# A change to a kernel

A Trainium2 kernel in raw Bass. Each change is traced through the code before it is run; then its result is given, and at the end why.

## The inputs

The reference program's inputs, by name, type and shape:

~~~text
L0_attn_x: float32 [4, 1024, 256]
L0_attn_w_attn: float32 [768, 256]
L0_attn_w_proj: float32 [256, 256]
L0_ffn_gate_w: float32 [8, 256]
L0_ffn_gate_b: float32 [8]
L0_ffn_expert_bias: float32 [8]
L0_ffn_w1: float32 [8, 256, 1024]
L0_ffn_b1: float32 [8, 1024]
L0_ffn_w2: float32 [8, 1024, 256]
L0_ffn_b2: float32 [8, 256]
~~~

## The kernel

This version passes the check below. Parts that the changes do not touch are left out, as marked.

~~~python
from contextlib import ExitStack
import concourse.bass as bass
from concourse import mybir
F32 = mybir.dt.float32
F16 = mybir.dt.float16
BF16 = mybir.dt.bfloat16
I32 = mybir.dt.int32
ALU = mybir.AluOpType
ACT = mybir.ActivationFunctionType
X_AX = mybir.AxisListType.X
B, T, D = 4, 1024, 256
NT = B * T
NC = NT // 128
CPB = T // 128
H = 16
E = 8
# ... lines 17 to 24 left out
C_ID, C_MASK, C_ME, C_MH, C_ONE, C_WT, C_SL, C_T, C_N = (0, 128, 256, 258, 266, 274, 282, 321, 322)
# ... lines 26 to 28 left out
        self.sem, self.n = sem, 0
    def up(self):
        self.n += 1
        return self.sem
def on(c):
    return 0 <= c < NC
# ... lines 35 to 38 left out
def program(nc, x, wall, wp, gb, eb, w1, b1, w2, b2, cst, cst2, tri, out):
    ctx = ExitStack()
    with ctx:
        def sb(name, shape, dt):
            return ctx.enter_context(nc.sbuf_tensor(name, shape, dt))
        def sem(name):
            return ctx.enter_context(nc.semaphore(name))
        PS = [ctx.enter_context(nc.psum_tensor(f"ps{i}", [128, 512], F32)) for i in range(8)]
        W = sb("W", [128, E * 8192], F16)
        ST = sb("ST", [128, 4096], F32)
        CT = sb("CT", [128, C_N], F32)
        XR = [sb(f"XR{i}", [128, 512], F32) for i in range(R)]
        xT = [sb(f"xT{i}", [128, 512], F16) for i in range(2)]
        WA = sb("WA", [128, 2, 2, 776], F16)
        AR = sb("AR", [128, 8960], F32)
        L = sb("L", [128, NC, E], F32)
        GBE = sb("GBE", [128, 2, E], F32)
        st6 = sb("st6", [128, 6], F32)
        mv = sb("mv", [128, 4, 2], F32)
        rsn = sb("rsn", [128, 2, 4, 2], F32)
        nv = sb("nv", [128, 4], F32)
        nr = sb("nr", [128, 2], F32)
        DN = sb("DN", [128, 16], F32)
        tri16 = sb("tri16", [128, 128], BF16)
        one16 = sb("one16", [128, 128], BF16)
        id16 = sb("id16", [128, 128], F16)
        B1 = sb("B1", [128, E, 8], F32)
# ... lines 66 to 72 stand in the diff
        EB = sb("EB", [128, E], F32)
        EH = sb("EH", [128, E], I32)
        SC = sb("SC", [128, E, 2], I32)
# ... lines 76 to 83 stand in the diff
        def cc(a, n, p=128):
            return CT[0:p, a:a + n]
# ... lines 86 to 93 stand in the diff
        Y32 = ar(6144, 256)
        YT2 = ar(6400, 256)
        XN = ar(6656, 256)
        V32 = [ar(6912 + 512 * i, 512).rearrange("p (h e) -> p h e", h=16) for i in range(2)]
        T32 = ar(7936, 512).rearrange("p (g h e) -> p g h e", g=2, h=8)
        WPF = ar(8448, 512).rearrange("p (k n) -> p k n", k=2)
        X16 = [t[:, 0:256].bitcast(F16) for t in XR]
# ... lines 101 to 113 stand in the diff
        R1 = VA[:, 0:256].rearrange("p (c e) -> p c e", e=E)
        R2 = VA[:, 256:512].rearrange("p (c e) -> p c e", e=E)
        O32 = VA[:, 512:768].rearrange("p (c e) -> p c e", e=E)
        TT = VA[:, 768:1032].rearrange("p (e c) -> p e c", e=E)
        PI = VA[:, 1032:1296].rearrange("p (e c) -> p e c", e=E)
        M1 = VA[:, 1296:1328]
        M2 = VA[:, 1328:1360]
        SLI = VA[:, 1360:1392].bitcast(I32)
        PLI = VA[:, 1392:1424].bitcast(I32)
        POSI = VA[:, 1424:1456].bitcast(I32)
        NSI = VA[:, 1456:1464].bitcast(I32)
# ... lines 125 to 130 left out
        EQS = VA[:, 0:624].bitcast(F16).rearrange("p (c s) -> p c s", c=32)
# ... lines 132 to 135 left out
        AO = [t[:, :].bitcast(F16).rearrange("p (c n) -> p c n", c=8) for t in XR[0:4]]
        wt = cc(C_WT, 8)
        NG = 4
        XG = [ar(i * 512, 512) for i in range(NG)]
        B2 = ar(2048, 2048)
        OUT = [ar(4096 + i * 256, 256) for i in range(3)]
        RB = [ar(4864 + i * 256, 256) for i in range(3)]
        es, es8, ids = (ar(6656 + i * NS, NS, I32) for i in range(3))
        XT16 = [ar(6144 + i * 256, 256, F16) for i in range(2)]
        H32 = [ST[:, i * 512:(i + 1) * 512] for i in range(2)]
        HH = [ST[:, 2048 + i * 256:2304 + i * 256].bitcast(F16) for i in range(4)]
        HL2 = [ST[:, 3072 + i * 256:3328 + i * 256].bitcast(F16) for i in range(4)]
        PT = PS[6][:, 0:256].bitcast(F16)
# ... lines 149 to 160 left out
        def weights(n):
            ex, i, q = n // 8, n % 8 // 4, n % 4
            src = staged(n, 1)
            if i == 0:
                o = ex * 8192 + q * 512
                return src, W[:, o:o + 512], W[:, o + 2048:o + 2560]
            o = ex * 8192 + 4096 + q * 1024
# ... lines 168 to 178 left out
            sem(n) for n in ("d_wall", "d_wp", "d_cst", "d_tri", "d_small", "d_cst2", "d_b2"))
        d_wm = [sem(f"d_wm{i}") for i in range(4)]
        d_ws = [sem(f"d_ws{i}") for i in range(4)]
        d_gat = [sem(f"d_gat{i}") for i in range(NG)]
        d_sca = [sem(f"d_sca{i}") for i in range(3)]
# ... lines 184 to 194 stand in the diff
            sem(n) for n in ("v_o16", "t_cnt", "v_es", "v_bo", "v_ao", "t_ids", "v_ids", "p_xg0"))
        v_rb, t_tx, a_tx, v_out, t_g2 = (sem(f"f_{n}") for n in ("rb", "ptx", "tx", "out", "g2"))
        t_g1, v_h, a_hh, v_hl, t_hd = (sem(f"f_{n}") for n in ("g1", "h", "hh", "hl", "hd"))
        dv, po = Count(sem("dv")), Count(sem("po"))
        def sync(e):
# ... lines 200 to 228 left out
            for p in range(NC + 5):
                c = p - 5
                if on(c):
                    e.wait_ge(S["res"], c + 1)
# ... lines 233 to 239 left out
                if on(c) and c + R < NC:
                    load_x(c + R)
                if p == NC:
                    e.wait_ge(v_wmx, NW)
                    e.dma_start(LC, cst2).then_inc(d_cst2, 16)
            e.dma_start(B2, b2).then_inc(d_b2, 16)
# ... lines 246 to 252 stand in the diff
            def xt(c):
                e.wait_ge(S["xl"], c + 1)
# ... lines 255 to 263 stand in the diff
            def x_part(c, l, k):
                return xT[c % 2][:, l * 256 + k * 128:l * 256 + (k + 1) * 128]
            def qk(c):
                e.wait_ge(S["xTc"], c + 1)
                if c == 0:
                    e.wait_ge(v_wa, 1)
                if c >= 1:
                    e.wait_ge(S["kt"], c)
# ... lines 272 to 275 left out
                            n += 1
                            a = e.matmul(PS[0][:, j * 128:(j + 1) * 128], WA[:, wl, k, j * 128:(j + 1) * 128],
                                         x_part(c, xl_, k), start=(n == 1), stop=(n == 6))
                a.then_inc(S["qk"], 1)
            def vg(c):
                if c >= 1:
                    e.wait_ge(S["lg"], c)
                    e.wait_ge(S["vh"], c)
                n = 0
                for k in range(2):
                    for xl_, wl in ((0, 0), (0, 1), (1, 0)):
                        n += 1
                        a = e.matmul(PS[1][:, 0:264], x_part(c, xl_, k), WA[:, wl, k, 512:776],
                                     start=(n == 1), stop=(n == 6))
                a.then_inc(S["vg"], 1)
            def ktr(c):
                e.wait_ge(S["phi"], c + 1)
# ... lines 293 to 317 stand in the diff
                e.wait_ge(S["t32"], n_state(c - 1))
                for g in range(2):
                    for i in range(2):
                        j = 2 * g + i
                        a = e.matmul(PS[5][:, j * 128:(j + 1) * 128], T32[:, g, 4 * i:4 * i + 4, :],
                                     QK[c % 2][:, g * 128:(g + 1) * 128], start=False, stop=True,
                                     skip_group_check=True)
                a.then_inc(S["in"], 1)
            def pv(c, i):
                e.wait_ge(s_[2 * i], c + 1)
                e.wait_ge(s_[2 * i + 1], c + 1)
                if i == 0:
                    e.wait_ge(S["vh"], c + 1)
                    if c >= 1:
                        e.wait_ge(S["y1"], c)
                for g in range(2):
                    for t in range(2):
                        for o in range(2):
                            j, b = 2 * g + i, 2 * t + o
                            a = e.matmul(PS[5][32 * b:32 * b + 32, j * 128:(j + 1) * 128],
                                         V32[c % 2][:, 8 * g + 4 * i + b, :],
                                         S32[2 * i + t][:, (2 * g + o) * 128:(2 * g + o + 1) * 128],
                                         start=(j == 0), stop=True, skip_group_check=True)
                a.then_inc(pv_[i], 1)
            def st(c):
                if c % CPB == CPB - 1:
                    return
                e.wait_ge(S["kt"], c + 1)
                e.wait_ge(S["vh"], c + 1)
                if n_state(c) > 1:
                    e.wait_ge(S["t32"], n_state(c) - 1)
                for g in range(2):
                    a = e.matmul(PS[6][:, g * 136:(g + 1) * 136], KT32[c % 2][:, g * 128:(g + 1) * 128],
                                 V32[c % 2][:, 8 * g:8 * g + 8, 0:17], start=(c % CPB == 0 and g == 0),
                                 stop=True, skip_group_check=True)
                a.then_inc(S["st"], 1)
            def yt1(c):
# ... lines 355 to 360 stand in the diff
                    a = e.transpose(PS[2][:, j * 128:(j + 1) * 128], YT1[:, j * 128:(j + 1) * 128], ID32)
                a.then_inc(S["yt1"], 1)
            def yt2(c):
                e.wait_ge(S["y"], c + 1)
                for k in range(2):
                    a = e.transpose(PS[2][:, k * 128:(k + 1) * 128], Y32[:, k * 128:(k + 1) * 128], ID32)
                a.then_inc(S["yt2"], 1)
            def pr(c):
                e.wait_ge(S["y2"], c + 1)
                if c == 0:
                    e.wait_ge(d_wp, 16)
                for k in range(2):
                    a = e.matmul(PS[2][:, 256:512], YT2[:, k * 128:(k + 1) * 128], WPF[:, k, :],
                                 start=(k == 0), stop=(k == 1))
                a.then_inc(S["pr"], 1)
            def counts():
                e.wait_ge(S["kt"], NC)
                e.wait_ge(p_tri, 1)
                e.wait_ge(v_o16, 2)
                e.matmul(PS[0][:, 0:256], tri16[:, :], O16, start=True, stop=True)
                e.wait_ge(p_one16, 1)
                e.matmul(PS[0][:, 256:512], one16[:, :], O16, start=True, stop=True).then_inc(t_cnt, 1)
            def mx(p):
                if p % 4 or not 1 <= p // 4 <= E:
# ... lines 385 to 414 stand in the diff
                    yt2(p - 4)
# ... lines 416 to 425 stand in the diff
                    counts()
                if p == 1:
                    e.wait_ge(v_bm, 1)
                    e.transpose(PBX, BM[:, :], ID32).then_inc(t_bmx, 1)
                if p == 2:
                    e.wait_ge(v_bmd, 1)
                    e.matmul(PBA, ONF[0:8, :], BMD[:, 0:8], start=True, stop=True).then_inc(t_bma, 1)
            e.wait_ge(v_bo, 1)
            for c in range(NC):
                if c % 8 == 0:
                    e.wait_ge(v_ao, c // 8 + 1)
                a = e.matmul(PS[1][:, 0:NS], AO[c // 8][:, c % 8, :], BO[:, c, :], start=(c == 0), stop=(c == NC - 1))
            a.then_inc(t_ids, 1)
            def tx(s):
                e.wait_ge(d_gat[s % NG], 16 * (s // NG + 1))
                if s >= 1:
                    e.wait_ge(a_tx, s)
                x16 = XG[s % NG][:, 0:256].bitcast(F16)
                for i in range(4):
                    a = e.transpose(PT[:, i * 128:(i + 1) * 128], x16[:, i * 128:(i + 1) * 128], id16[:, :])
                a.then_inc(t_tx, 1)
# ... lines 447 to 450 left out
            def g1(s, f):
# ... lines 452 to 458 left out
                for k in range(2):
                    for wl, xl in ((0, 0), (0, 1), (1, 0)):
                        n += 1
                        off = wl * 2048 + k * 1024 + f * 128
                        a = e.matmul(dst, W[:, off:off + 57472][:, bass.ds(at[s], 128)],
                                     XT16[s % 2][:, xl * 256 + k * 128:xl * 256 + (k + 1) * 128],
# ... lines 465 to 467 left out
            def g2(s, f):
                h, fs = 2 * s + f // 4, slice(f % 4 * 128, f % 4 * 128 + 128)
# ... lines 470 to 473 left out
                off = 4096 + f * 512
                for src, w in ((HH, 512), (HL2, 256)):
                    a = e.matmul(PS[4 + s % 2][:, 0:w], src[h % 4][:, fs], W[:, off:off + 57344 + w][:, bass.ds(at[s], w)],
                                 start=(f == 0 and w == 512), stop=(f == 7), skip_group_check=True)
                if f == 3:
# ... lines 479 to 487 stand in the diff
                    g1(s, f)
                    if f == 2 and s + 1 < NS:
                        tx(s + 1)
                    if f == 4 and s + 1 < NS:
                        expert(s + 1)
                if t >= LAG:
                    g2((t - LAG) // 8, (t - LAG) % 8)
        def vector(e):
            e.wait_ge(d_wall, 16)
            e.tensor_tensor(SQ, WF, WF, ALU.mult).then_inc(v_sq, 1)
            def na(c):
# ... lines 499 to 506 left out
                if c >= 4:
                    e.wait_ge(S["nn"], c // 2 - 1)
                e.tensor_scalar(r_[:, 1], mv[:, c % 4 - 1:c % 4 + 1, 1], 1e-5, None, ALU.add).then_inc(dv.up(), 1)
                e.wait_ge(dv.sem, dv.n)
                e.tensor_scalar(r_[:, 2].bitcast(I32), r_[:, 1].bitcast(I32), 1, None,
                                ALU.logical_shift_right).then_inc(dv.up(), 1)
                e.wait_ge(dv.sem, dv.n)
                e.tensor_scalar(r_[:, 0].bitcast(I32), r_[:, 2].bitcast(I32), -1.0, float(0x5f3759df),
                                ALU.mult, ALU.add).then_inc(S["na"], 1)
            def nb(c):
                e.wait_ge(S["nn"], c // 2 + 1)
                if c >= 1:
                    e.wait_ge(S["xl"], c)
                e.tensor_scalar(XN, XR[c % R][:, 256:512], mv[:, c % 4, 0:1],
                                rsn[:, c // 2 % 2, 0, c % 2:c % 2 + 1],
                                ALU.subtract, ALU.mult).then_inc(S["nb"], 1)
# ... lines 523 to 530 stand in the diff
            e.tensor_scalar(ni[:, 0:1], nv[:, 2:3].bitcast(I32), 23, None, ALU.logical_shift_right).then_inc(dv.up(), 1)
            e.wait_ge(dv.sem, dv.n)
            e.tensor_scalar(ni[:, 0:1], ni[:, 0:1], 20, 240, ALU.max, ALU.min).then_inc(dv.up(), 1)
            e.wait_ge(dv.sem, dv.n)
            e.tensor_scalar(ni[:, 0:1], ni[:, 0:1], 1.0, None, ALU.add).then_inc(dv.up(), 1)
# ... lines 536 to 547 stand in the diff
            e.wait_ge(a_wa, 1)
            e.scalar_tensor_tensor(WA[:, 1, :, :], WF, sv(0), WA[:, 0, :, :], ALU.mult, ALU.subtract).then_inc(v_wa, 1)
            e.wait_ge(d_small, 48)
            e.tensor_reduce(BM[:, :], B1[:, :, :], X_AX, ALU.max, apply_absolute_value=True).then_inc(v_bm, 1)
            def largest_b1():
                e.wait_ge(t_bmx, 1)
                e.tensor_reduce(BMD[:, 8:9], PBX, X_AX, ALU.max).then_inc(dv.up(), 1)
                e.wait_ge(dv.sem, dv.n)
                e.tensor_scalar(BMD[:, 0:8], cc(C_ID, 8, 8), BMD[:, 8:9], None, ALU.mult).then_inc(v_bmd, 1)
            def exponent_b1():
                e.wait_ge(t_bma, 1)
                e.tensor_scalar(EB[:, :], PBA, 2.0 ** -47, 2.0 ** 113, ALU.max, ALU.min).then_inc(v_eb1, 1)
                e.wait_ge(v_eb1, 1)
                e.tensor_scalar(EB[:, :].bitcast(I32), EB[:, :].bitcast(I32), EXP, None,
                                ALU.bitwise_and).then_inc(dv.up(), 1)
                e.wait_ge(dv.sem, dv.n)
                e.tensor_scalar(EB[:, :].bitcast(I32), EB[:, :].bitcast(I32), float(1 << 23), None,
                                ALU.add).then_inc(dv.up(), 1)
                e.wait_ge(dv.sem, dv.n)
# ... lines 567 to 585 stand in the diff
                e.wait_ge(S["st"], n_state(c))
                if n_inter(c) > 0:
                    e.wait_ge(S["in"], n_inter(c))
                e.tensor_tensor(T32[:, :, :, 0:17], PS[6][:, 0:272].rearrange("p (g h e) -> p g h e", g=2, h=8),
                                mh, ALU.mult).then_inc(S["t32"], 1)
            def y(c):
# ... lines 592 to 594 left out
                e.tensor_scalar(d, o[:, :, 16:17], 1e-6, None, ALU.add).then_inc(dv.up(), 1)
# ... lines 596 to 600 left out
                e.tensor_tensor(Y32.rearrange("p (h e) -> p h e", h=16), o[:, :, 0:16],
                                d.broadcast_to((128, 16, 16)), ALU.mult).then_inc(S["y"], 1)
            def res(c):
                xb = XR[c % R]
                e.wait_ge(S["pr"], c + 1)
                e.tensor_tensor(xb[:, 256:512], PS[2][:, 256:512], xb[:, 256:512], ALU.add).then_inc(S["res"], 1)
            def w_max(n):
                if n >= NW:
                    return
                ex = n // 8
                e.wait_ge(d_wm[n % 4], 16 * (n // 4 + 1))
                e.tensor_reduce(MX8[:, n % 8 // 4, n % 4:n % 4 + 1], staged(n, 0), X_AX, ALU.max,
                                apply_absolute_value=True).then_inc(v_wmx, 1)
                if n % 8 == 7:
                    e.wait_ge(v_wmx, n + 1)
                    e.tensor_reduce(MX[:, ex, :], MX8[:, :, :], X_AX, ALU.max).then_inc(v_mx, 1)
            def largest(p):
# ... lines 618 to 624 stand in the diff
                ex = p // 4 - 1
                m = PMA
                e.wait_ge(t_mxa, ex + 1)
                e.tensor_scalar(m, PMA, 2.0 ** -47, 2.0 ** 113, ALU.max, ALU.min).then_inc(v_sc, 1)
                e.wait_ge(v_sc, 3 * ex + 1)
                e.tensor_scalar(m.bitcast(I32), m.bitcast(I32), EXP, None, ALU.bitwise_and).then_inc(v_sc, 1)
                e.wait_ge(v_sc, 3 * ex + 2)
                e.tensor_scalar(SC[:, ex, :], m.bitcast(I32), -1.0, 268.0 * 2 ** 23,
                                ALU.mult, ALU.add).then_inc(v_sc, 1)
            def scales_ffn():
                m, u = EM[:, :, :].bitcast(I32), float(1 << 23)
                e.wait_ge(v_sc, 3 * E)
                e.tensor_scalar(m, SC[:, :, :], -1.0, 268 * u, ALU.mult, ALU.add).then_inc(dv.up(), 1)
                e.wait_ge(dv.sem, dv.n)
                e.scalar_tensor_tensor(EH[:, :], m[:, :, 0], 9 * u, EB[:, :].bitcast(I32),
                                       ALU.add, ALU.max).then_inc(dv.up(), 1)
                e.wait_ge(dv.sem, dv.n)
                e.tensor_scalar(SB[:, :], EH[:, :], -1.0, 268 * u, ALU.mult, ALU.add)
                e.scalar_tensor_tensor(TAs[:, :, 0], m[:, :, 0], 117 * u, EH[:, :], ALU.add, ALU.subtract)
                e.scalar_tensor_tensor(TAs[:, :, 1], m[:, :, 1], -155 * u, EH[:, :], ALU.add,
                                       ALU.add).then_inc(dv.up(), 1)
                e.wait_ge(dv.sem, dv.n)
                e.tensor_scalar(TAs[:, :, :], TAs[:, :, :], u, 254 * u, ALU.max, ALU.min)
                e.tensor_tensor(B1S[:, :].rearrange("p (x f) -> p x f", x=E), B1[:, :, :],
                                SB[:, :].bitcast(F32).rearrange("p (x o) -> p x o", o=1).broadcast_to((128, E, 8)),
                                ALU.mult).then_inc(v_ffn, 1)
            def pick(c0, c1):
# ... lines 652 to 656 left out
                e.wait_ge(S["lg"], c1)
                e.tensor_tensor(r2, L[:, c0:c1, :], bm(GBE[:, 0, :], n), ALU.add).then_inc(dv.up(), 1)
                e.wait_ge(dv.sem, dv.n)
                e.tensor_tensor(r1, r2, bm(GBE[:, 1, :], n), ALU.add).then_inc(dv.up(), 1)
                e.wait_ge(dv.sem, dv.n)
                e.tensor_reduce(m1, r1, X_AX, ALU.max).then_inc(dv.up(), 1)
# ... lines 663 to 665 left out
                e.tensor_tensor(r2, r2, w, ALU.mult).then_inc(dv.up(), 1)
                e.wait_ge(dv.sem, dv.n)
                e.tensor_reduce(m2, r2, X_AX, ALU.max).then_inc(dv.up(), 1)
# ... lines 669 to 672 left out
            def bases():
                e.wait_ge(t_cnt, 1)
                e.tensor_copy(TT[:, :, 1:NC + 1],
# ... lines 676 to 678 left out
                e.tensor_tensor_scan(VA[:, 1032:1296], LC[:, D_RST:D_RST + 264], VA[:, 768:1032], 0.0,
                                     ALU.mult, ALU.add).then_inc(dv.up(), 1)
                e.wait_ge(dv.sem, dv.n)
                e.tensor_scalar(NSI, PI[:, :, NC], 127.0, None, ALU.add).then_inc(dv.up(), 1)
# ... lines 683 to 687 left out
                e.tensor_tensor_scan(CSF, cc(C_ONE, 8), NSF, 0.0, ALU.mult, ALU.add).then_inc(dv.up(), 1)
                e.wait_ge(dv.sem, dv.n)
                e.tensor_tensor(BAS, CSF, NSF, ALU.subtract).then_inc(dv.up(), 1)
                e.wait_ge(dv.sem, dv.n)
                e.tensor_scalar(BAS, BAS, 128.0, None, ALU.mult).then_inc(dv.up(), 1)
                e.wait_ge(dv.sem, dv.n)
            def ranks():
                e.tensor_tensor(PI[:, :, 0:NC], PI[:, :, 0:NC], bc(BAS, NC), ALU.add).then_inc(dv.up(), 1)
                e.wait_ge(dv.sem, dv.n)
                e.tensor_tensor(R1, PS[0][:, 0:256].rearrange("p (c e) -> p c e", e=E),
                                PI[:, :, 0:NC].rearrange("p e c -> p c e"), ALU.add).then_inc(dv.up(), 1)
                e.wait_ge(dv.sem, dv.n)
                e.tensor_tensor(R1, R1, O32, ALU.mult).then_inc(dv.up(), 1)
                e.wait_ge(dv.sem, dv.n)
                e.tensor_reduce(M1, R1, X_AX, ALU.add).then_inc(dv.up(), 1)
# ... lines 703 to 707 left out
                e.wait_ge(dv.sem, dv.n - 1)
                e.tensor_copy(M1, SLI).then_inc(dv.up(), 1)
                e.wait_ge(dv.sem, dv.n - 1)
                e.tensor_copy(M2, PLI).then_inc(dv.up(), 1)
# ... lines 712 to 720 stand in the diff
                    largest_b1()
                if p == 3:
                    exponent_b1()
                if on(p - 3):
                    s_mask(p - 3, 0)
# ... lines 726 to 745 stand in the diff
                if p == NC + 1:
                    pick(NC - 1, NC)
                if p == NC + 2:
                    bases()
                if p == NC + 3:
                    ranks()
            e.tensor_tensor(BO, EQS, bc(LC[:, D_ID:D_ID + 32], NS), ALU.mult).then_inc(v_bo, 1)
            for g in range(4):
                e.wait_ge(d_scr[g], 16 * (NC // R))
                e.tensor_tensor(AO[g], bm(LC[:, D_P:D_P + 128], 8), bc(M2[:, 8 * g:8 * g + 8], 128),
                                ALU.is_equal).then_inc(v_ao, 1)
            e.tensor_tensor(GE, bc(cc(C_SL, NS), 7), bm(CSF[:, 0:7], NS), ALU.is_ge).then_inc(dv.up(), 1)
            e.wait_ge(dv.sem, dv.n)
            e.tensor_reduce(ESF, GE, X_AX, ALU.add).then_inc(dv.up(), 1)
            e.wait_ge(t_ids, 1)
            pid = PS[1][:, 0:NS]
            e.tensor_scalar(IDZ, pid, 0.0, 2048.0, ALU.is_equal, ALU.mult).then_inc(dv.up(), 1)
            e.wait_ge(dv.sem, dv.n)
            e.scalar_tensor_tensor(IDP, pid, 0.0, IDZ, ALU.is_gt, ALU.subtract).then_inc(dv.up(), 1)
            e.wait_ge(dv.sem, dv.n)
            e.scalar_tensor_tensor(ids[:, :], pid, 2048.0, IDP, ALU.add, ALU.subtract).then_inc(v_ids, 1)
            e.tensor_copy(es[:, :], ESF)
            e.tensor_scalar(es8[:, :], ESF, 8192.0, None, ALU.mult).then_inc(v_es, 1)
# ... lines 769 to 773 left out
            def bias(s, q):
# ... lines 775 to 781 left out
                e.scalar_tensor_tensor(H32[h % 2].rearrange("p (f n) -> p f n", f=4),
                                       PS[h % 4][:, :].rearrange("p (f n) -> p f n", f=4),
                                       TAs[:, :, 0][:, bass.ds(at[s], 1)].bitcast(F32), b,
                                       ALU.mult, ALU.add).then_inc(v_h, 1)
            def low(h):
# ... lines 787 to 792 left out
                e.scalar_tensor_tensor(HL2[h % 4], H32[h % 2], 0.0, HH[h % 4], ALU.max, ALU.subtract).then_inc(v_hl, 1)
            def rest(s):
# ... lines 795 to 799 left out
                e.tensor_tensor(RB[s % 3], XG[s % NG][:, 256:512], B2[:, bass.ds(at[s] * 256, 256)],
                                ALU.add).then_inc(v_rb, 1)
            def add_up(s):
# ... lines 803 to 807 left out
                e.scalar_tensor_tensor(OUT[s % 3], PS[4 + s % 2][:, 0:256], ta, RB[s % 3],
                                       ALU.mult, ALU.add).then_inc(dv.up(), 1)
                e.wait_ge(dv.sem, dv.n)
                e.scalar_tensor_tensor(OUT[s % 3], PS[4 + s % 2][:, 256:512], ta, OUT[s % 3],
                                       ALU.mult, ALU.add).then_inc(v_out, 1)
# ... lines 813 to 825 left out
        def scalar(e):
            e.wait_ge(v_sv, 1)
            e.activation(WA[:, 0, :, :], WF, ACT.Copy, scale=sv(0)).then_inc(a_wa, 1)
            def xh(c):
                e.wait_ge(S["nb"], c + 1)
                e.activation(X16[c % R][:, 0:256], XN, ACT.Copy).then_inc(S["xh"], 1)
            def xTc(c):
                e.wait_ge(S["xt"], c + 1)
                if c >= 2:
                    e.wait_ge(S["vg"], c - 1)
# ... lines 836 to 852 stand in the diff
                    e.wait_ge(S["st"], n_state(c - 2))
                e.activation(KT32[c % 2], PS[0][:, 0:256], ACT.Copy).then_inc(S["kt"], 1)
            def vh(c):
                e.wait_ge(S["vg"], c + 1)
                if c == 0:
                    e.wait_ge(p_v32, 1)
# ... lines 859 to 867 stand in the diff
                    e.wait_ge(S["yt1"], c)
                e.activation(YT1, PS[5][:, :], ACT.Copy).then_inc(S["y1"], 1)
            def y2(c):
                e.wait_ge(S["yt2"], c + 1)
                if c >= 1:
                    e.wait_ge(S["pr"], c)
                e.activation(YT2, PS[2][:, 0:256], ACT.Copy).then_inc(S["y2"], 1)
            def w_hi(n):
                if not 0 <= n < NW:
                    return
                src, hi_, _ = weights(n)
                e.wait_ge(a_wsc, n + 1)
                e.activation(hi_, src, ACT.Copy).then_inc(a_whi, 1)
            def w_scale(n):
# ... lines 882 to 884 left out
                e.wait_ge(v_sc, 3 * (n // 8 + 1))
                e.wait_ge(d_ws[n % 4], 16 * (n // 4 + 1))
                e.activation(src, src, ACT.Copy,
                             scale=SC[:, n // 8, n % 8 // 4:n % 8 // 4 + 1].bitcast(F32)).then_inc(a_wsc, 1)
            for p in range(NC + 5):
                if on(p - 4):
                    y1(p - 4)
                if on(p - 2):
# ... lines 893 to 909 stand in the diff
                    relu(p - 1)
                    exp(p - 1)
            def tx(s):
                e.wait_ge(t_tx, s + 1)
                if s >= 2:
                    e.wait_ge(t_g1, 2 * (s - 2) + 2)
                e.activation(XT16[s % 2], PT, ACT.Copy).then_inc(a_tx, 1)
            def high(h):
# ... lines 918 to 923 left out
                e.activation(HH[h % 4], H32[h % 2], ACT.Relu).then_inc(a_hh, 1)
            tx(0)
            for s in range(NS):
                if s + 1 < NS:
                    tx(s + 1)
                high(2 * s)
                high(2 * s + 1)
        def gpsimd(e):
            e.memset(ONF, 1.0).then_inc(p_ones, 1)
            e.wait_ge(d_cst, 16)
            e.tensor_copy(id16[:, :], cc(C_ID, 128)).then_inc(p_id, 1)
            def nn(c):
                r_ = rsn[:, c // 2 % 2, :, :]
                e.wait_ge(S["na"], c // 2 + 1)
                for k in range(3):
                    m = 1.0 if k < 2 else float(2 ** XSH)
                    e.tensor_tensor(nr[:, :], r_[:, 0], r_[:, 0], ALU.mult).then_inc(po.up(), 1)
                    e.wait_ge(po.sem, po.n)
                    e.tensor_tensor(nr[:, :], nr[:, :], r_[:, 1], ALU.mult).then_inc(po.up(), 1)
                    e.wait_ge(po.sem, po.n)
                    e.tensor_scalar(nr[:, :], nr[:, :], -0.5 * m, 1.5 * m, ALU.mult, ALU.add).then_inc(po.up(), 1)
                    e.wait_ge(po.sem, po.n)
                    a = e.tensor_tensor(r_[:, 0], r_[:, 0], nr[:, :], ALU.mult)
                    if k < 2:
                        a.then_inc(po.up(), 1)
                        e.wait_ge(po.sem, po.n)
                a.then_inc(S["nn"], 1)
            def xl(c):
                e.wait_ge(S["xh"], c + 1)
# ... lines 953 to 963 stand in the diff
                    return
                src, hi, lo_ = weights(n)
                e.wait_ge(a_whi, n + 1)
                e.tensor_tensor(lo_, src, hi, ALU.subtract).then_inc(p_wlo, 1)
            for p in range(NC + 5):
                if on(p) and p % 2 == 0:
                    nn(p + 1)
                if p == 1:
                    for v in V32:
# ... lines 973 to 979 stand in the diff
                if on(p - 2):
                    km(p - 2)
                if on(p):
                    xl(p)
                w_lo(2 * (p - 5) + 1)
            e.wait_ge(pv_[1], NC)
# ... lines 986 to 988 left out
            for c in range(NC - R, NC):
# ... lines 990 to 1015 left out
def kernel(**inputs):
# ... lines 1017 to 1035 left out
    cst[:, C_ID:C_ID + 128] = np.eye(128)
    cst[:, C_MASK:C_MASK + 128] = i[None, :] >= i[:, None]
    cst[:, C_ME:C_ME + 2] = (i[:, None] // 16 % 2) == np.arange(2)[None]
# ... lines 1039 to 1059 left out
~~~

## The check

Each version is built for the chip and then run in the instruction-level simulator with its race detector on. The run must end, and the outputs must be finite and agree with the reference within bounds. A version can fail by a data race, a semaphore race, a deadlock, NaN or inf, wrong values, a read of memory that it has not written, or a refusal by the build. The simulator fills memory that was never written with NaN and refuses most reads of bytes that still belong to an earlier tile.

## Change 1, to the kernel above

~~~diff
--- before.py
+++ after.py
@@ -66,7 +66,8 @@
         B1S = sb("B1S", [128, E * 8], F32)
         MX8 = sb("MX8", [128, 2, 4], F32)
         MX = sb("MX", [128, E, 2], F32)
-        MM = sb("MM", [1, E, 2], F32)
+        MM = sb("MM", [2, E], F32)
+        MMD = sb("MMD", [2, E, 2], F32)
         BM = sb("BM", [128, E], F32)
         BMD = sb("BMD", [8, 9], F32)
         EM = sb("EM", [128, E, 2], F32)
@@ -76,8 +77,8 @@
         SB = sb("SB", [128, E], I32)
         TAs = sb("TAs", [128, E, 2], I32)
         ni = sb("ni", [128, 4], I32)
-        SI = sb("SI", [128, 4], I32)
-        SV = sb("SV", [128, 4], I32)
+        SI = sb("SI", [128, 2], I32)
+        SV = sb("SV", [128, 2], I32)
         def ar(a, n, dt=F32):
             v = AR[:, a:a + n]
             return v if dt == F32 else v.bitcast(dt)
@@ -86,8 +87,7 @@
         def sv(i):
             return SV[:, i:i + 1].bitcast(F32)
         QK = [ar(512 * i, 512) for i in range(2)]
-        HL = [ar(1024 + 512 * i, 512, F16).rearrange("p (s n) -> p s n", s=2) for i in range(2)]
-        KM = [ar(2048 + 512 * i, 512, F16).rearrange("p (o s n) -> p o s n", o=2, s=2) for i in range(2)]
+        QM = [ar(2048 + 512 * i, 512).rearrange("p (g o n) -> p g o n", g=2, o=2) for i in range(2)]
         S32 = [ar(3072 + 512 * i, 512) for i in range(4)]
         KT32 = [ar(5120 + 256 * i, 256) for i in range(2)]
         YT1 = ar(5632, 512)
@@ -101,13 +101,15 @@
         WF = ar(0, 1552).rearrange("p (k n) -> p k n", k=2)
         SQ = ar(1552, 1552).rearrange("p (k n) -> p k n", k=2)
         ONF = ar(3200, 128)
+        ON2 = ar(1552, 128)[0:2, :]
         TRI = ar(3328, 128)
         ID32 = cc(C_ID, 128)
-        PMX = PS[7][0:1, 256:512].rearrange("p (i n) -> p i n", i=2)
-        PMA = PS[7][:, 0:2]
-        PBX = PS[2][0:8, 0:128]
-        PBA = PS[2][:, 128:136]
-        PX = PS[7][:, 0:256].bitcast(F16)
+        PSC = [PS[i] for i in (2, 3, 4, 7)]
+        PMX = PS[1][0:2, 264:392]
+        PMA = PS[1][:, 392:394]
+        PBX = PS[1][0:8, 264:392]
+        PBA = PS[1][:, 400:408]
+        PX = PS[0][:, 256:512].bitcast(F16)
         msk = cc(C_MASK, 128).rearrange("p (o n) -> p o n", o=1).broadcast_to((128, 4, 128))
         mh = cc(C_MH, 8).rearrange("p (o h z) -> p o h z", o=1, z=1).broadcast_to((128, 2, 8, 17))
         VA = ST[:, 0:2048]
@@ -184,11 +186,11 @@
         p_ones, p_id, p_one16, p_tri, p_v32 = (sem(n) for n in ("p_ones", "p_id", "p_one16", "p_tri", "p_v32"))
         t_bmx, v_bmd, t_bma, v_eb1 = (sem(n) for n in ("t_bmx", "v_bmd", "t_bma", "v_eb1"))
         v_sq, t_sq, v_sv, a_wa, v_wa, v_bm = (sem(n) for n in ("v_sq", "t_sq", "v_sv", "a_wa", "v_wa", "v_bm"))
-        names = ("na", "nn", "nb", "xh", "xl", "xt", "xTc", "qk", "relu", "exp", "phi", "hi", "lo", "km", "ktr", "kt",
+        names = ("na", "nn", "nb", "xh", "xl", "xt", "xTc", "qk", "relu", "exp", "phi", "km", "sc", "ktr", "kt",
                  "vg", "vh", "lg", "in", "st", "t32", "y1", "yt1", "y", "yt2", "y2", "pr", "res")
         S = {n: sem(f"s_{n}") for n in names}
         s_ = [sem(f"s_s{i}") for i in range(4)]
-        sc_, pv_ = ([sem(f"s_{n}{i}") for i in range(2)] for n in ("sc", "pv"))
+        pv_ = [sem(f"s_pv{i}") for i in range(2)]
         v_wmx, a_wsc, a_whi, p_wlo = (sem(n) for n in ("v_wmx", "a_wsc", "a_whi", "p_wlo"))
         v_mx, t_mx, v_mm, t_mxa, v_sc, v_ffn = (sem(n) for n in ("v_mx", "t_mx", "v_mm", "t_mxa", "v_sc", "v_ffn"))
         v_o16, t_cnt, v_es, v_bo, v_ao, t_ids, v_ids, p_xg0 = (
@@ -246,7 +248,7 @@
         def tensor(e):
             e.wait_ge(p_ones, 1)
             e.wait_ge(v_sq, 1)
-            for n0, n1, bank in ((0, 512, 0), (512, 776, 1)):
+            for n0, n1, bank in ((0, 512, 3), (512, 776, 4)):
                 for k in range(2):
                     a = e.matmul(PS[bank][:, 0:n1 - n0], ONF, SQ[:, k, n0:n1], start=(k == 0), stop=(k == 1))
             a.then_inc(t_sq, 1)
@@ -255,9 +257,7 @@
                 if c == 0:
                     e.wait_ge(p_id, 1)
                 if c >= 1:
-                    e.wait_ge(S["xTc"], c)
-                if c // 4 >= 1:
-                    e.wait_ge(v_sc, 3 * (c // 4))
+                    e.wait_ge(S["phi"], c)
                 for i in range(4):
                     a = e.transpose(PX[:, i * 128:(i + 1) * 128], X16[c % R][:, i * 128:(i + 1) * 128], id16[:, :])
                 a.then_inc(S["xt"], 1)
@@ -293,25 +293,21 @@
                 for g in range(2):
                     a = e.transpose(PS[0][:, g * 128:(g + 1) * 128], QK[c % 2][:, 256 + g * 128:384 + g * 128], ID32)
                 a.then_inc(S["ktr"], 1)
-            def scores(c, i):
+            def scores(c):
                 e.wait_ge(S["km"], c + 1)
-                if i == 0:
-                    if c >= 1:
-                        e.wait_ge(s_[2], c)
-                        e.wait_ge(s_[3], c)
+                if c == 0:
+                    e.wait_ge(v_sv, 1)
                 else:
-                    e.wait_ge(s_[0], c + 1)
-                    e.wait_ge(s_[1], c + 1)
-                for b in range(4):
-                    g, o = b // 2, b % 2
-                    for n, (kl, ql) in enumerate(((0, 0), (0, 1), (1, 0))):
-                        for t in range(2):
-                            r0 = 32 * (2 * i + t)
-                            a = e.matmul(PS[3 + t][:, b * 128:(b + 1) * 128],
-                                         KM[c % 2][r0:r0 + 32, o, kl, g * 128:(g + 1) * 128],
-                                         HL[c % 2][r0:r0 + 32, ql, g * 128:(g + 1) * 128],
-                                         start=(n == 0), stop=(n == 2))
-                a.then_inc(sc_[i], 1)
+                    for r in range(4):
+                        e.wait_ge(s_[r], c)
+                if c >= 2:
+                    e.wait_ge(S["res"], c - 1)
+                for g in range(2):
+                    for r in range(4):
+                        rows = slice(32 * r, 32 * r + 32)
+                        a = e.matmul(PSC[r][:, g * 256:(g + 1) * 256], QK[c % 2][rows, 256 + g * 128:384 + g * 128],
+                                     QM[c % 2][rows, g], start=True, stop=True)
+                a.then_inc(S["sc"], 1)
             def inter(c):
                 if c % CPB == 0:
                     return
@@ -355,6 +351,7 @@
                 e.wait_ge(S["y1"], c + 1)
                 if c == 0:
                     e.wait_ge(v_eb1, 1)
+                e.wait_ge(s_[0], min(c + 2, NC))
                 if c >= 1:
                     e.wait_ge(S["res"], c)
                 for j in range(4):
@@ -385,30 +382,27 @@
                     return
                 ex = p // 4 - 1
                 e.wait_ge(v_mx, ex + 1)
-                e.wait_ge(S["xTc"], min(p, NC))
-                for i in range(2):
-                    a = e.transpose(PMX[:, i, :], MX[:, ex, i:i + 1], ID32)
-                a.then_inc(t_mx, 1)
+                e.transpose(PMX, MX[:, ex, :], ID32).then_inc(t_mx, 1)
             def mxa(p):
                 if p % 4 or not 1 <= p // 4 <= E:
                     return
                 ex = p // 4 - 1
                 e.wait_ge(v_mm, ex + 1)
-                e.matmul(PMA, cc(C_MASK, 128, 1), MM[:, ex, :], start=True, stop=True).then_inc(t_mxa, 1)
+                if ex == 0:
+                    e.wait_ge(p_one16, 1)
+                e.matmul(PMA, ON2, MMD[:, ex, :], start=True, stop=True).then_inc(t_mxa, 1)
             for p in range(NC + 5):
                 if on(p - 3):
-                    scores(p - 3, 0)
+                    scores(p - 3)
+                    st(p - 3)
+                if on(p - 2):
+                    ktr(p - 2)
+                if on(p - 1):
+                    xt(p - 1)
                 if on(p - 4):
                     yt1(p - 4)
-                if on(p - 1):
-                    xt(p - 1)
                 if on(p - 3):
-                    st(p - 3)
                     pv(p - 3, 0)
-                    scores(p - 3, 1)
-                if on(p - 2):
-                    ktr(p - 2)
-                if on(p - 3):
                     inter(p - 3)
                 mx(p)
                 if on(p - 4):
@@ -416,10 +410,10 @@
                 if on(p - 1):
                     qk(p - 1)
                 mxa(p)
+                if on(p - 4):
+                    pr(p - 4)
                 if on(p - 1):
                     vg(p - 1)
-                if on(p - 4):
-                    pr(p - 4)
                 if on(p - 3):
                     pv(p - 3, 1)
                 if p == NC + 2:
@@ -479,9 +473,9 @@
                     a.then_inc(t_hd, 1)
                 if f == 7:
                     a.then_inc(t_g2, 1)
-            tx(0)
             e.wait_ge(v_es, 1)
             expert(0)
+            tx(0)
             for t in range(8 * NS + LAG):
                 s, f = t // 8, t % 8
                 if s < NS:
@@ -523,8 +517,8 @@
             na(0)
             na(1)
             e.wait_ge(t_sq, 1)
-            e.tensor_reduce(nv[:, 0:1], PS[0][:, :], X_AX, ALU.max)
-            e.tensor_reduce(nv[:, 1:2], PS[1][:, 0:264], X_AX, ALU.max).then_inc(dv.up(), 1)
+            e.tensor_reduce(nv[:, 0:1], PS[3][:, :], X_AX, ALU.max)
+            e.tensor_reduce(nv[:, 1:2], PS[4][:, 0:264], X_AX, ALU.max).then_inc(dv.up(), 1)
             e.wait_ge(dv.sem, dv.n)
             e.tensor_tensor(nv[:, 2:3], nv[:, 0:1], nv[:, 1:2], ALU.max).then_inc(dv.up(), 1)
             e.wait_ge(dv.sem, dv.n)
@@ -536,12 +530,8 @@
             e.wait_ge(dv.sem, dv.n)
             e.tensor_scalar(ni[:, 0:1], ni[:, 0:1], 1, None, ALU.logical_shift_right).then_inc(dv.up(), 1)
             e.wait_ge(dv.sem, dv.n)
-            e.tensor_scalar(ni[:, 2:3], ni[:, 0:1], 59, None, ALU.max).then_inc(dv.up(), 1)
             e.tensor_scalar(SI[:, 0:1], ni[:, 0:1], -1.0, 205.0, ALU.mult, ALU.add)
-            e.tensor_scalar(SI[:, 3:4], ni[:, 0:1], 39.0, None, ALU.add)
-            e.wait_ge(dv.sem, dv.n)
-            e.tensor_scalar(SI[:, 1:2], ni[:, 2:3], 2.0, -19.0, ALU.mult, ALU.add)
-            e.tensor_scalar(SI[:, 2:3], ni[:, 2:3], -1.0, 200.0, ALU.mult, ALU.add).then_inc(dv.up(), 1)
+            e.tensor_scalar(SI[:, 1:2], ni[:, 0:1], 39.0, None, ALU.add).then_inc(dv.up(), 1)
             e.wait_ge(dv.sem, dv.n)
             e.tensor_scalar(SV[:, :], SI[:, :], 23, None, ALU.logical_shift_left).then_inc(v_sv, 1)
             nb(0)
@@ -567,19 +557,12 @@
             def phi(c):
                 e.wait_ge(S["exp"], c + 1)
                 e.scalar_tensor_tensor(QK[c % 2], PS[0][:, :], 1.0, QK[c % 2], ALU.min, ALU.add).then_inc(S["phi"], 1)
-            def lo(c):
-                e.wait_ge(S["hi"], c + 1)
-                if c >= 2:
-                    e.wait_ge(S["km"], c - 1)
-                e.scalar_tensor_tensor(HL[c % 2][:, 1, :], QK[c % 2], sv(2), HL[c % 2][:, 0, :],
-                                       ALU.mult, ALU.subtract).then_inc(S["lo"], 1)
             def s_mask(c, r):
-                e.wait_ge(sc_[r // 2], c + 1)
+                e.wait_ge(S["sc"], c + 1)
                 if c >= 1:
                     e.wait_ge(pv_[r // 2], c)
-                e.scalar_tensor_tensor(S32[r].rearrange("p (b n) -> p b n", b=4),
-                                       PS[3 + r % 2][:, :].rearrange("p (b n) -> p b n", b=4),
-                                       sv(1), msk, ALU.mult, ALU.mult).then_inc(s_[r], 1)
+                e.tensor_tensor(S32[r].rearrange("p (b n) -> p b n", b=4),
+                                PSC[r][:, :].rearrange("p (b n) -> p b n", b=4), msk, ALU.mult).then_inc(s_[r], 1)
             def t32(c):
                 if c % CPB == CPB - 1:
                     return
@@ -618,7 +601,10 @@
                 if p % 4 or not 1 <= p // 4 <= E:
                     return
                 e.wait_ge(t_mx, p // 4)
-                e.tensor_reduce(MM[:, p // 4 - 1, :], PMX, X_AX, ALU.max).then_inc(v_mm, 1)
+                m = MM[:, p // 4 - 1:p // 4]
+                e.tensor_reduce(m, PMX, X_AX, ALU.max).then_inc(dv.up(), 1)
+                e.wait_ge(dv.sem, dv.n)
+                e.tensor_scalar(MMD[:, p // 4 - 1, :], cc(C_ID, 2, 2), m, None, ALU.mult).then_inc(v_mm, 1)
             def scale(p):
                 if p % 4 or not 1 <= p // 4 <= E:
                     return
@@ -712,9 +698,7 @@
                 e.wait_ge(dv.sem, dv.n - 1)
                 e.tensor_tensor(EQS, bm(cc(C_SL, NS), NC), bc(M1, NS), ALU.is_equal).then_inc(dv.up(), 1)
                 e.wait_ge(dv.sem, dv.n)
-            for p in range(NC + 6):
-                if on(p - 5):
-                    res(p - 5)
+            for p in range(NC + 5):
                 if on(p - 2):
                     phi(p - 2)
                 if p == 2:
@@ -726,20 +710,19 @@
                     s_mask(p - 3, 1)
                 if on(p - 4):
                     y(p - 4)
-                if on(p - 2):
-                    lo(p - 2)
                 if on(p - 3):
                     s_mask(p - 3, 2)
                     s_mask(p - 3, 3)
+                    t32(p - 3)
                 largest(p)
-                if on(p - 3):
-                    t32(p - 3)
                 if on(p) and p > 0:
                     nb(p)
                 w_max(2 * p)
+                scale(p)
                 if on(p + 2):
                     na(p + 2)
-                scale(p)
+                if on(p - 4):
+                    res(p - 4)
                 w_max(2 * p + 1)
                 if p == NC:
                     pick(0, NC - 1)
@@ -836,17 +819,14 @@
                 e.activation(xT[c % 2][:, :], PX, ACT.Copy).then_inc(S["xTc"], 1)
             def relu(c):
                 e.wait_ge(S["qk"], c + 1)
+                if c >= 2:
+                    e.wait_ge(S["sc"], c - 1)
                 if n_inter(c - 2) > 0:
                     e.wait_ge(S["in"], n_inter(c - 2))
-                e.activation(QK[c % 2], PS[0][:, :], ACT.Relu, scale=sv(3)).then_inc(S["relu"], 1)
+                e.activation(QK[c % 2], PS[0][:, :], ACT.Relu, scale=sv(1)).then_inc(S["relu"], 1)
             def exp(c):
                 e.wait_ge(S["relu"], c + 1)
-                e.activation(PS[0][:, :], PS[0][:, :], ACT.Exp, scale=sv(3)).then_inc(S["exp"], 1)
-            def hi(c):
-                e.wait_ge(S["phi"], c + 1)
-                if c >= 2:
-                    e.wait_ge(sc_[1], c - 1)
-                e.activation(HL[c % 2][:, 0, :], QK[c % 2], ACT.Copy, scale=sv(2)).then_inc(S["hi"], 1)
+                e.activation(PS[0][:, :], PS[0][:, :], ACT.Exp, scale=sv(1)).then_inc(S["exp"], 1)
             def kt(c):
                 e.wait_ge(S["ktr"], c + 1)
                 if n_state(c - 2) > 0:
@@ -859,9 +839,9 @@
                 if c >= 2:
                     e.wait_ge(pv_[1], c - 1)
                 e.activation(V32[c % 2][:, :, 0:16], PS[1][:, 0:256].rearrange("p (h e) -> p h e", h=16), ACT.Copy,
-                             scale=sv(3)).then_inc(S["vh"], 1)
+                             scale=sv(1)).then_inc(S["vh"], 1)
             def lg(c):
-                e.activation(L[:, c, :], PS[1][:, 256:264], ACT.Copy, scale=sv(3)).then_inc(S["lg"], 1)
+                e.activation(L[:, c, :], PS[1][:, 256:264], ACT.Copy, scale=sv(1)).then_inc(S["lg"], 1)
             def y1(c):
                 e.wait_ge(pv_[1], c + 1)
                 if c >= 1:
@@ -893,17 +873,15 @@
                     vh(p - 2)
                     lg(p - 2)
                 w_scale(2 * (p - 5))
+                if on(p - 2):
+                    kt(p - 2)
                 if on(p - 1):
                     xTc(p - 1)
-                if on(p - 2):
-                    hi(p - 2)
                 w_hi(2 * (p - 5))
                 w_scale(2 * (p - 5) + 1)
-                if on(p - 2):
-                    kt(p - 2)
-                w_hi(2 * (p - 5) + 1)
                 if on(p - 4):
                     y2(p - 4)
+                w_hi(2 * (p - 5) + 1)
                 if on(p):
                     xh(p)
                 if on(p - 1):
@@ -953,11 +931,12 @@
                 x16 = X16[c % R]
                 e.tensor_tensor(x16[:, 256:512], XN, x16[:, 0:256], ALU.subtract).then_inc(S["xl"], 1)
             def km(c):
-                e.wait_ge(S["lo"], c + 1)
+                e.wait_ge(S["phi"], c + 1)
                 if c >= 2:
-                    e.wait_ge(sc_[1], c - 1)
+                    e.wait_ge(S["sc"], c - 1)
                 for o in range(2):
-                    a = e.tensor_scalar(KM[c % 2][:, o], HL[c % 2][:, :, 256:512], cc(C_ME + o, 1), None, ALU.mult)
+                    a = e.tensor_scalar(QM[c % 2][:, :, o, :], QK[c % 2][:, 0:256].rearrange("p (g n) -> p g n", g=2),
+                                        cc(C_ME + o, 1), None, ALU.mult)
                 a.then_inc(S["km"], 1)
             def w_lo(n):
                 if not 0 <= n < NW:
@@ -973,7 +952,9 @@
                         e.memset(v[:, :, 16:17], 1.0)
                         e.memset(v[:, :, 17:32], 0.0)
                     e.memset(T32[:, :, :, :], 0.0).then_inc(p_v32, 1)
-                    e.memset(one16[:, :], 1.0).then_inc(p_one16, 1)
+                    e.memset(one16[:, :], 1.0)
+                    e.wait_ge(t_sq, 1)
+                    e.memset(ON2, 1.0).then_inc(p_one16, 1)
                     e.wait_ge(d_tri, 16)
                     e.tensor_copy(tri16[:, :], TRI).then_inc(p_tri, 1)
                 w_lo(2 * (p - 5))
~~~

### Trace

1. Hunks in order.
 - Buffers: `MM` becomes [2, E]; `MMD` [2, E, 2] is new; `SI`, `SV` shrink to two columns.
 - Arena: `HL`, `KM` go; `QM` is at 2048..3072; `ON2` at 1552..1680.
 - PSUM: `PSC` = banks 2, 3, 4, 7; `PMX`, `PMA`, `PBX`, `PBA` move to bank 1, columns 264..408; `PX` moves to bank 0, columns 256..512.
 - Semaphores: `hi`, `lo`, `sc_` go; `sc` is new.
 - Tensor: square sums in banks 3 and 4; `xt` waits on `phi`; `scores` becomes one fp32 pass; `yt1` gains an `s_[0]` wait; `mx` loses its `xTc` wait; `mxa` uses `ON2`; the loop is reordered; `tx(0)` follows `expert(0)`.
 - Vector: `nv` reads, `SI`, `s_mask`, `largest`, loop order, `res(p-4)`.
 - Scalar: `relu` waits on `sc`, `sv(1)` replaces `sv(3)`, `kt` precedes `xTc`. GpSimd: `km` writes `QM`; `ON2` memset.

2. Scales. `SI[:, 1:2]` takes the `+39` that was column 3, and every `sv(3)` became `sv(1)`; `sv(2)` has no user left in the printed lines. The wait on `dv.n` before the `SV` shift follows the increment on column 1. Column 0 carries no increment; it is issued before column 1 on the same queue with another instruction after it. Values carry over.

3. Head mapping. Row group r holds two heads. `QM[rows, g]` has o in the next dimension, masked by `C_ME + o` (i // 16 % 2 == o), so `PSC[r]` block 2g+o is head 8g+2r+o. `pv` pairs `S32[2*i+t]` block 2g+o with V head 8g+4i+2t+o, the same head. Four row groups go to four different banks, and the Trainium skill's PSUM page says that different row tiles cannot access the same bank at the same time. The mapping is right.

4. Buffer reuse. `km(c)` waits `S["sc"] >= c - 1`, so scores(c-2) has finished with `QM[c % 2]`. `relu(c)` waits the same count before overwriting `QK[c % 2]`; `kt(c-2)` precedes it on the scalar queue and follows `ktr(c-2)`. First trip: `QM[0]` covers SQ, but phi(0) follows qk(0), which waits `v_wa`, which follows `t_sq`. Closed.

5. `ON2` lies over SQ. `e.wait_ge(t_sq, 1)` precedes the memset and `p_one16` follows it; `mxa` waits for it at ex 0. `MMD` = identity 2x2 times m per partition, and `ON2` (2x128) transposed times it gives [128, 2], both maxima on all partitions. Written before read, legal shapes.

6. Can the new waits form a cycle? At p = 4: scores(1) needs s_[r] >= 1 (vector p = 3) and km(1), gpsimd p = 3. `yt1(0)` waits s_[0] >= 2, which needs scores(1), issued above it. Vector then runs y(0), masks 2 and 3, t32(1), `largest(4)` needing mx(4), `scale(4)` needing mxa(4), then res(0) needing pr(0), after mxa. At p = 35, min(33, 32) = 32 caps the wait, and res(31) runs there, inside NC + 5. No cycle appears.

7. Bank 2 is now shared by `PSC[0]` and `yt1`/`yt2`/`pr`. scores(c) waits `S["res"] >= c - 1`, so res(c-2) is done; `yt1(c)` waits s_[0] >= c + 2, so mask 0 of chunk c+1 has been read. Bank 2 is closed.

8. Bank 0 is now shared by `PX` (256..512), `qk` (0..512) and `ktr` (0..256). Tensor order is `ktr(p - 2)` then `xt(p - 1)`. `ktr` ends in `a.then_inc(S["ktr"], 1)`; scalar's `kt(p-2)` waits that and reads `PS[0][:, 0:256]`. Question: does `xt(p-1)` wait for `kt(p-2)`? Its waits are `S["xl"] >= p` and `S["phi"] >= p - 1`. At p = 5: xl >= 5 and phi >= 4, that is phi(3). kt(3) is not in either: phi(3) follows exp(3) at scalar p = 4, while kt(3) is issued at scalar p = 5 and itself waits for ktr(3). xl(4) follows xh(4), issued at scalar p = 4. Nothing orders kt(3) with the four transposes of xt(4). As soon as ktr(3) finishes, TensorE writes columns 256..512 of bank 0 while ScalarE reads columns 0..256 over the same 128 partitions. The Trainium skill's PSUM page states that a TensorE write and a ScalarE read in one bank and quadrant collide, also at disjoint columns.

9. Does that depend on timing? In the first trip, p = 2, ktr(0) and xt(1) stand next to each other with kt(0) released by the first. If xl(1) is late the transposes could fall after kt(0), but no semaphore makes it so. Over 31 trips the two are unordered each time.

10. Bank 1. `mx(p)` at p = 4 writes `PS[1][0:2, 264:392]`. The removed line `e.wait_ge(S["xTc"], min(p, NC))` had put the old transposes after `xTc`, which read other columns of the same bank 7. Now vh(2) and lg(2), scalar p = 4, read bank 1. Tensor's waits before mx(4) reach phi(2), y1(0), s_[0] and s_[1] >= 2, vh >= 2 (vh(1)), t32 and v_mx >= 1. None implies vh(2) or lg(2). Unordered too, in quadrant 0.

11. Also in bank 1: after `mxa(4)` vector runs the first `scale` step on `PMA` in place, while tensor goes to pr(0) and `vg(3)`, which waits lg >= 3 and vh >= 3 but not `v_sc`. The dropped `xt` wait on `v_sc` had covered this bank's predecessor. Similarly the p = 1 transpose into `PBX` can meet vh(0). All touch different bytes.

12. Weighing. Arithmetic, lifetimes, head mapping and semaphore progress hold on the printed lines. The fault met first is the bank sharing: bank 1 already at p = 1 with `PBX`, then bank 0 from p = 2 on, `kt` against the following `xt`, repeated every chunk. The bytes are disjoint, so a detector that judged bytes alone would let the version through; the check counts a bank conflict as a race. The forecast is a data race by PSUM bank conflict.

Verdict before the run: it fails with a data race (chance of passing: 30 in 100).

### Result

The version failed with a data race.

~~~text
PsumBankConflict: PSUM bank conflict (core 0): Activation READ(ps1) and the earlier PE WRITE(ps1) both use PSUM bank 1, partitions 0-31, and nothing orders them: the earlier instruction is PE instruction #39 and engine Activation is only synchronized with PE instructions through #38.
Prior Instruction I-97 :  PE Matmult wait:S[v_bm]>=1 out=[dt.float32@ps1_set+264:[[512, 8], [1, 128]]] in=[dt.float32@CT_set:[[322, 128], [1, 128]], dt.float32@BM_set:[[8, 128], [1, 8]]] start_tensor_calc=True stop_tensor_calc=True is_transpose=True tile_size=(128, 32) tile_position=(0, 0)  update:S[t_bmx]++1
Current Instruction I-19286 : ACT Activation wait:S[p_v32]>=1 out=[dt.float32@AR_set+6912:[[8960, 128], [32, 16], [1, 16]]] in=[dt.float32@ps1_set:[[512, 128], [1, 256]], 0, dt.float32@SV_set+1:[[2, 128], [1, 1]], 0] func=ActivationFunctionType.Copy  update:S[s_vh]++1
~~~

## Trying a fix

Step 11's last case fired: PE instruction #39 is the `PBX` transpose after `v_bm`; the Activation read is `vh(0)`, synchronized through #38. Steps 8 and 10 and step 11's first case remain. Bank 7, which ScalarE never reads, suits the small results; `xt` needs `kt`.

~~~diff
--- before.py
+++ after.py
@@ -106,8 +106,8 @@
         ID32 = cc(C_ID, 128)
         PSC = [PS[i] for i in (2, 3, 4, 7)]
-        PMX = PS[1][0:2, 264:392]
-        PMA = PS[1][:, 392:394]
-        PBX = PS[1][0:8, 264:392]
-        PBA = PS[1][:, 400:408]
+        PMX = PS[7][0:2, 264:392]
+        PMA = PS[7][:, 392:394]
+        PBX = PS[7][0:8, 264:392]
+        PBA = PS[7][:, 400:408]
         PX = PS[0][:, 256:512].bitcast(F16)
         msk = cc(C_MASK, 128).rearrange("p (o n) -> p o n", o=1).broadcast_to((128, 4, 128))
@@ -258,5 +258,5 @@
                     e.wait_ge(p_id, 1)
                 if c >= 1:
-                    e.wait_ge(S["phi"], c)
+                    e.wait_ge(S["kt"], c)
                 for i in range(4):
                     a = e.transpose(PX[:, i * 128:(i + 1) * 128], X16[c % R][:, i * 128:(i + 1) * 128], id16[:, :])
@@ -298,4 +298,5 @@
                 if c == 0:
                     e.wait_ge(v_sv, 1)
+                    e.wait_ge(v_eb1, 1)
                 else:
                     for r in range(4):
@@ -303,4 +304,6 @@
                 if c >= 2:
                     e.wait_ge(S["res"], c - 1)
+                if c % 4 == 2:
+                    e.wait_ge(v_sc, 3 * (c // 4 + 1))
                 for g in range(2):
                     for r in range(4):
@@ -383,4 +386,5 @@
                 ex = p // 4 - 1
                 e.wait_ge(v_mx, ex + 1)
+                e.wait_ge(s_[3], p - 2)
                 e.transpose(PMX, MX[:, ex, :], ID32).then_inc(t_mx, 1)
             def mxa(p):
~~~

Bank 1 keeps only `vg`, `vh` and `lg`. In bank 7, `mx(p)` follows mask 3 of chunk p-3, and the next scores follow `v_sc`, or `v_eb1` at first. `xt(c)` follows `kt(c-1)` in bank 0. The new risk is a cycle, but each wait names work that needs only earlier tensor instructions; `v_sc` ends at 24 = 3E. Left-out DMA waits and a further hidden fault are what could still fail it. Chance of passing: 83 in 100.

The patched version passed the check.

The run reports neither the reported pair nor any other fault the check looks for, on the inputs it ran; it was not run on a chip. The patch cures the fault, though no hunk was tested alone. It gives up the overlap of `xt` with the previous `kt`. Bank 3 could also have held the small results, with `s_[1]`. "Bank 1 keeps only" holds inside the loop: later `e.matmul(PS[1][:, 0:NS]` writes it.

## Why change 1 failed

The deciding rule is in the Trainium skill's PSUM page: a TensorE write and a ScalarE read at once in one bank and quadrant collide, disjoint columns included, with an error and mostly wrong reads. In the starting kernel `PBX` was in bank 2, away from `vh`'s bank 1, and `PX` in bank 7, away from `kt`'s bank 0. A chip can raise that error and return wrong reads whenever the two overlap; nothing in the failing version prevents that.

The trace in hindsight. The forecast of the trace was right. Step 11 names the reported pair and step 12 ranks it first, though step 11 gives it one sentence while steps 8 to 10 trace other pairs. The deciding steps 8, 10, 11 and 12 hold.

The result settles step 12's doubt: the detector judges by bank, not by bytes alone.

The failing run did not reach the other races, but the patched version closes each. `xt(4)` waits for `S["kt"]` at 4, so it follows `kt(3)`. `mx(4)` writes bank 7 after mask 3 of chunk 1, and `vh(2)` and `lg(2)` read bank 1. `vg(3)` no longer shares a bank with `PMA`; `scores(2)`, which does, waits for `v_sc` at 3.

To carry over. When a result moves into spare columns of a PSUM bank, list every access to that bank in the same quadrant and find the wait that orders the new write, and each new read, against every access by another engine, whatever the columns.
